# A change to a kernel

A Trainium2 kernel in raw Bass. Each change is traced through the code before it is run; then its result is given, and at the end why.

## The inputs

From the reference program:

~~~python
kernel_name = 'mk_macaron_d1_jaxref_r8_867f2d'
_drawn_inputs = setup_inputs
def setup_inputs(seed: int=0):
    np.random.seed(seed)
    _w = jnp.asarray
    def _L0_attn_setup():
        import jax, jax.numpy as jnp
        import numpy as np
        B, L, D = (2, 256, 128)
        H, HD = (16, 64)
        LD = 32
        key = jax.random.key(seed)
        ks = jax.random.split(key, 6)
        s = lambda fan_in: 1.0 / np.sqrt(fan_in)
        x_bld = jax.random.normal(ks[0], (B, L, D), dtype=jnp.float32)
        Wq = jax.random.normal(ks[1], (D, H, HD), dtype=jnp.float32) * s(D)
        Wkv_down = jax.random.normal(ks[2], (D, LD), dtype=jnp.float32) * s(D)
        Wk_up = jax.random.normal(ks[3], (LD, H, HD), dtype=jnp.float32) * s(LD)
        Wv_up = jax.random.normal(ks[4], (LD, H, HD), dtype=jnp.float32) * s(LD)
        Wout = jax.random.normal(ks[5], (H, HD, D), dtype=jnp.float32) * s(H * HD)
        return {'x_bld': x_bld, 'Wq': Wq, 'Wkv_down': Wkv_down, 'Wk_up': Wk_up, 'Wv_up': Wv_up, 'Wout': Wout}
    _L0_attn_in = _L0_attn_setup()
    def _L0_ffn_setup():
        import jax, jax.numpy as jnp
        import numpy as np
        INT4_QMAX = 7.0
        def simulate_quantize_int4(w):
            scale = jnp.max(jnp.abs(w)) / INT4_QMAX
            q = jnp.clip(jnp.round(w / scale), -8.0, 7.0)
            return q * scale
        key = jax.random.key(seed)
        k_x, k_w, k_bias, k_a, k_b = jax.random.split(key, 5)
        d_in, features, rank = (128, 128, 16)
        x = jax.random.normal(k_x, (4, 1024, d_in), dtype=jnp.float32)
        kernel = jax.random.normal(k_w, (d_in, features), dtype=jnp.float32)
        bias = jax.random.normal(k_bias, (features,), dtype=jnp.float32)
        a = jax.random.normal(k_a, (d_in, rank), dtype=jnp.float32) * (1.0 / np.sqrt(d_in))
        b = jax.random.normal(k_b, (rank, features), dtype=jnp.float32) * 0.01
        return {'x': x, 'kernel': kernel, 'bias': bias, 'a': a, 'b': b}
    _L0_ffn_in = _L0_ffn_setup()
    _d = {'L0_attn_x_bld': _L0_attn_in['x_bld'], 'L0_attn_Wq': _L0_attn_in['Wq'], 'L0_attn_Wkv_down': _L0_attn_in['Wkv_down'], 'L0_attn_Wk_up': _L0_attn_in['Wk_up'], 'L0_attn_Wv_up': _L0_attn_in['Wv_up'], 'L0_attn_Wout': _L0_attn_in['Wout'], 'L0_ffn_kernel': _L0_ffn_in['kernel'], 'L0_ffn_bias': _L0_ffn_in['bias'], 'L0_ffn_a': _L0_ffn_in['a'], 'L0_ffn_b': _L0_ffn_in['b']}
    _x0 = _d['L0_attn_x_bld']
    _d['L0_attn_x_bld'] = jax.random.normal(jax.random.fold_in(jax.random.key(seed), 1), (16, 512, 128), dtype=_x0.dtype)
    del _x0
    return _d
def setup_inputs(seed=0):
    import zlib
    import numpy as np
    out = dict(_drawn_inputs(seed))
    spreads = {}
    factors = {'L0_ffn_a': 8.0, 'L0_ffn_b': 8.0}
    for name, (base, spread) in spreads.items():
        noise = np.random.default_rng([zlib.crc32(name.encode()), seed]).standard_normal(out[name].shape)
        drawn = base * np.exp(spread * noise) if base else spread * noise
        out[name] = jnp.asarray(drawn.astype(out[name].dtype))
    for name, factor in factors.items():
        out[name] = (out[name] * factor).astype(out[name].dtype)
    return out
~~~

## The kernel

This version passes the check below. Parts that the changes do not touch are left out, as marked.

~~~python
from contextlib import ExitStack
import concourse.bass as bass
from concourse import mybir
F32 = mybir.dt.float32
F32R = mybir.dt.float32r
ALU = mybir.AluOpType
ACT = mybir.ActivationFunctionType
AX = mybir.AxisListType
P = 128
B, L, D = 16, 512, 128
H, HD, LD = 16, 64, 32
RANK = 16
TT = L // P
HG = P // LD
G = H // HG
EPS = 1e-5
# ... lines 17 to 37 stand in the diff
           + [(1, u) for u in HALF_UNITS[A_DELAY:]] + [(1, None)])
A_UNITS = len(A_ORDER)
MAX_T = [A_ORDER.index((half, None)) for half in range(2)]
LAST_OF_HALF = [max(v for v, (of, u) in enumerate(A_ORDER) if of == half and u) for half in range(2)]
# ... lines 42 to 50 stand in the diff
def wait_batch(eng, sem, t, off, per, k):
    if isinstance(t, int):
        if t * per + off * per + k > 0:
            eng.wait_ge(sem, t * per + off * per + k)
    else:
# ... lines 56 to 75 stand in the diff
TAIL_AT = [7, 10, 12]
# ... lines 77 to 96 left out
def macaron_block(nc, x, wq, wkv_down, wk_up, wv_up, wout, ffn_w, ffn_bias, ffn_a, ffn_b, out):
    ctx = ExitStack()
    with ctx:
        def sb(name, shape, dt=F32):
            return ctx.enter_context(nc.sbuf_tensor(name, shape, dt))
        def sem(name):
# ... lines 103 to 112 stand in the diff
        b_in = sb("b_in", [RANK, D])
        half_bias = sb("half_bias", [P, D])
        identity = sb("identity", [P, P])
# ... lines 116 to 118 left out
        wq_t = sb("wq_t", [P, H // 2, D])
# ... lines 120 to 150 left out
        xn = sb("xn", [P, TT, D])
        xn_t = sb("xn_t", [P, L])
        x_high = sb("x_high", [P, L], F32R)
# ... lines 154 to 177 stand in the diff
            if t == B - 1 and u >= WIDE_FROM:
                return wide_scores[(u - WIDE_FROM) % len(wide_scores)]
            return (score0, score1)[u % 2]
# ... lines 181 to 203 left out
        qh_made = sem("qh_made")
# ... lines 205 to 207 left out
        q_stacked = [[sem(f"q_stacked{half}{pair}") for pair in range(2)] for half in range(2)]
        keys_landed = sem("keys_landed")
        lat_landed = sem("lat_landed")
        a_full = sem("a_full")
        a_free = sem("a_free")
        max_made = sem("max_made")
        mask_made = sem("mask_made")
        mask_kept = sem("mask_kept")
# ... lines 216 to 222 stand in the diff
        y_free = sem("y_free")
# ... lines 224 to 239 left out
        def wait_batch_alone(eng, sem, t, off, per, k):
            wait_batch(eng, sem, t, off, per, k)
# ... lines 242 to 247 stand in the diff
        def is_first(t):
            return isinstance(t, int) and t == -2
        def front_bank(t, u):
            own = (score0, score1, y_bank, den_bank)
            return own[u - 3] if is_first(t) and 3 <= u < 3 + G else aux
# ... lines 253 to 268 stand in the diff
            sp.dma_start(ffn_in[:], ffn_w).then_inc(ffn_loaded, DMA)
            sp.dma_start(x_in[:, 0], x_tiles[0]).then_inc(x_loaded[0], DMA)
            bias = ffn_bias.rearrange("(o f) -> o f", o=1).broadcast_to([P, D])
            sp.dma_start(half_bias[:], bias).then_inc(bias_loaded, DMA)
# ... lines 273 to 276 left out
            ):
                sp.dma_start(dst, src).then_inc(late_loaded, DMA)
            def one_round(t, par):
                attend, top, prep, end = stages(t)
# ... lines 281 to 288 stand in the diff
                if top:
                    wait_batch_alone(sp, f_free, t, 1, F_UNITS, 9)
                    wait_batch_alone(sp, pv_done, t, -1, STEPS, STEPS)
                    sp.dma_start(lat[1 - par][:], lat_staged[:]).then_inc(lat_landed, DMA)
                if end:
                    wait_batch_alone(sp, x1_saved[1 - par], t, -1, *nth(1 - par))
                    wait_batch_alone(sp, t_free, t, -2, T_UNITS, 1)
                    sp.dma_start(x1_back[:], out_tiles[t - 1]).then_inc(x1_loaded, DMA)
                if not isinstance(t, int) or t + 3 < B:
                    wait_batch_alone(sp, f_normed, t, 1, 2, 1)
                    wait_batch_alone(sp, xb_made, t, 1, 1, 1)
                    sp.dma_start(x_in[:, 1 - par], x_tiles[t + 3]).then_inc(x_loaded[1 - par], DMA)
# ... lines 301 to 322 left out
            sp.wait_ge(out_stored, DMA * B)
            for saved in x1_saved:
                sp.wait_ge(saved, DMA * B // 2)
        @block.gpsimd
        def _(pool):
            nc.gpsimd.memset(identity[:], 0.0).then_inc(const_made, 1)
# ... lines 329 to 331 left out
            pool.wait_ge(const_made, 4)
# ... lines 333 to 370 stand in the diff
                    nc.gpsimd.memset(group_ones[:, of, of::G * TT], 1.0).then_inc(ones_made, 1)
                pool.wait_ge(ones_made, G * TT)
            def one_round(t, par):
                attend, top, prep, end = stages(t)
                front_at = FIRST_FRONT_AT if t == -1 else FRONT_AT
                def scale_and_bias(moments, per, off, mv, var, rstd, shift, chain, links, done):
                    wait_batch_alone(pool, moments, t, off, per, per)
                    nc.gpsimd.tensor_scalar(var, mv[:, :, 1], EPS, None, ALU.add).then_inc(chain, 1)
                    nc.gpsimd.tensor_scalar(shift[:, 0], mv[:, :, 0], -1.0, None, ALU.mult).then_inc(chain, 1)
# ... lines 380 to 383 left out
                def first_rstd(off):
                    wait_batch_alone(pool, f_moments, t, off, 2, 1)
                    nc.gpsimd.tensor_scalar(f_var[:, 0], f_mv[:, 0, :, 1], EPS, None, ALU.add).then_inc(f_pool, 1)
                    nc.gpsimd.tensor_scalar(first_shift[:, 0], f_mv[:, 0, :, 0], -1.0, None, ALU.mult).then_inc(f_pool, 1)
# ... lines 388 to 390 left out
                    nc.gpsimd.tensor_tensor(first_shift[:, 1], first_shift[:, 0], f_rstd[:, 0], ALU.mult).then_inc(f_rstd_made, 1)
                def close_y(i):
# ... lines 393 to 395 left out
                    nc.gpsimd.tensor_tensor(y_norm[:, :, tile], y_sb[:, :, tile], y_norm[:, :, tile],
                                            ALU.mult).then_inc(y_normed, 1)
# ... lines 398 to 404 stand in the diff
                    total = first_probs[g % 2][:, heads, j * P:L]
                    nc.gpsimd.tensor_tensor(total, total, later_probs[j - 1][:, heads], ALU.add).then_inc(added, 1)
# ... lines 407 to 413 left out
                def scale_y(g):
# ... lines 415 to 417 left out
                    nc.gpsimd.tensor_tensor(y_norm[:, g, :], y_sb[:, g, :], y_norm[:, g, :], ALU.mult).then_inc(y_normed, 1)
                for s in range(STEPS):
# ... lines 420 to 423 left out
                    for g in range(G):
                        if attend and end and s == SCALE_AT[g]:
                            scale_y(g)
                    if end and not attend and s == SCALE_AT[0]:
# ... lines 428 to 439 stand in the diff
                                       f_pool, 6, f_rstd_made)
                    if end and s == TAIL_AT[0] + 1:
# ... lines 442 to 444 left out
                    if is_first(t) and s == 0:
                        pool.wait_ge(w_dve, 3)
                        pool.wait_ge(bias_loaded, DMA)
                        nc.gpsimd.tensor_scalar(half_bias[:], half_bias[:], 0.5, None, ALU.mult).then_inc(const_made, 1)
# ... lines 449 to 464 left out
        def _(act):
            for dst, src in ((a_in[:], ffn_a), (b_in[:], ffn_b)):
                act.dma_start(dst, src).then_inc(ffn_loaded, DMA)
            for dst, src in (
                (wq_in[:], wq.rearrange("d h k -> d (h k)")),
                (wk_in[:], wk_up.rearrange("c h k -> c (h k)")),
# ... lines 471 to 480 stand in the diff
            act.wait_ge(x_loaded[0], DMA)
# ... lines 482 to 484 left out
            last.then_inc(f_normed, 1)
# ... lines 486 to 507 stand in the diff
                    wait_batch(act, y_normed, t, off - 1, G, g + 1)
                    nc.scalar.activation(y_sb[:, g, :], y_bank[:], ACT.Copy).then_inc(y_free, 1)
# ... lines 510 to 533 left out
                for s in range(STEPS):
# ... lines 535 to 538 left out
                    if end and s - 1 == TAIL_AT[1]:
                        wait_batch(act, t_full, t, -1, T_UNITS, 2)
                        nc.scalar.activation(xn3_t[:], aux[:], ACT.Copy).then_inc(t_free, 1)
                    if prep and s - 1 in front_at:
                        u = front_at.index(s - 1)
                        wait_batch(act, f_full, t, 2, F_UNITS, u + 1)
                        if u == 0:
                            nc.scalar.activation(xn_t[:], front_bank(t, u)[:], ACT.Copy).then_inc(f_free, 1)
# ... lines 547 to 549 left out
                        elif u == 2:
                            nc.scalar.activation(x_high[:], front_bank(t, u)[:], ACT.Copy).then_inc(xh_made, 1)
# ... lines 552 to 560 stand in the diff
                            nc.scalar.activation(lat_staged[:].rearrange("p i c -> p (i c)"), front_bank(t, u)[:, 0:TT * LD],
                                                 ACT.Copy).then_inc(f_free, 1)
# ... lines 563 to 583 left out
        def _(pe):
# ... lines 585 to 597 left out
            def query_products():
                pe.wait_ge(w_dve, 4)
                for j in range(H // 2):
                    for odd in range(2):
                        rows = slice(odd * HD, (odd + 1) * HD)
# ... lines 603 to 605 left out
            def value_products():
# ... lines 607 to 612 left out
                for j in range(H // 2):
                    for odd, o_bank in enumerate((y_bank, den_bank)):
                        rows = slice(odd * HD, (odd + 1) * HD)
                        e, g = (2 * j + odd) % HG, (2 * j + odd) // HG
                        last = nc.tensor.matmul(o_bank[e * LD:(e + 1) * LD, g * D:(g + 1) * D], wv_t[rows, j, :],
                                                wout_in[rows, j, :], start=True, stop=True)
                last.then_inc(w_pe, 1)
# ... lines 620 to 632 stand in the diff
                            pe.wait_ge(a_free, B * A_UNITS)
# ... lines 634 to 645 stand in the diff
                        wait_batch(pe, y_free, t, off, G, g)
                    for e in range(HG):
# ... lines 648 to 650 left out
                def weigh_ones(off, s):
# ... lines 652 to 657 left out
                        stay_busy_by_columns(BUSY[0])
# ... lines 659 to 665 stand in the diff
                                                    probs_of(s)[:, e, (i - j) * P:(i - j + 1) * P],
                                                    start=(g == 0 and j == DEN_PARTS[0] and i == j),
                                                    stop=(g == G - 1 and j == DEN_PARTS[-1] and i == TT - 1))
# ... lines 669 to 705 stand in the diff
                    bank = front_bank(t, u)
# ... lines 707 to 710 left out
                    if is_first(t) and u == 4 + G:
                        pe.wait_ge(late_loaded, 5 * DMA)
# ... lines 713 to 743 left out
                def tail_waits(u):
# ... lines 745 to 748 left out
                    elif u == 0:
                        pe.wait_ge(f_free, F_UNITS * B)
# ... lines 751 to 763 stand in the diff
                        if attend:
# ... lines 765 to 849 left out
        def _(dve):
# ... lines 851 to 899 left out
            def keep_values():
# ... lines 901 to 903 left out
                for odd, o_bank in enumerate((y_bank, den_bank)):
                    for e in (odd, odd + 2):
                        rows = slice(e * LD, (e + 1) * LD)
                        last = nc.vector.tensor_copy(w_out[rows].rearrange("p g o -> p (g o)"), o_bank[rows, :])
                last.then_inc(w_dve, 1)
            def one_round(t, par):
                attend, top, prep, end = stages(t)
# ... lines 911 to 915 left out
                def moments(stats, mv, chain, per, k, off, done):
                    wait_batch_alone(dve, chain, t, off, per, k)
                    for i in range(TT):
                        last = nc.vector.bn_aggr(mv[:, i, :], stats[:, i, :])
# ... lines 920 to 954 stand in the diff
                            nc.vector.tensor_tensor(total, total, later_probs[j - 1][:, heads], ALU.add).then_inc(added, 1)
                def next_statistics():
                    wait_batch(dve, x_loaded[1 - par], t, 3, *nth(1 - par))
# ... lines 958 to 995 left out
                for s in range(STEPS):
# ... lines 997 to 1033 left out
                        statistics(x2, t_stats, t_dve)
                        moments(t_stats, t_mv, t_dve, 1, 1, -1, t_moments)
# ... lines 1036 to 1042 stand in the diff
                        low = keys_staged[LD:2 * LD, :]
                        nc.vector.tensor_tensor(low, front_bank(t, 3 + G)[LD:2 * LD, :], low.bitcast(F32),
# ... lines 1045 to 1086 left out
~~~

## The check

Each version is built for the chip and then run in the instruction-level simulator with its race detector on. The run must end, and the outputs must be finite and agree with the reference within bounds. A version can fail by a data race, a semaphore race, a deadlock, NaN or inf, wrong values, a read of memory that it has not written, or a refusal by the build. The simulator fills memory that was never written with NaN and refuses most reads of bytes that still belong to an earlier tile.

## Change 1, to the kernel above

~~~diff
--- before.py
+++ after.py
@@ -17,21 +17,33 @@
 QMAX = 7.0
 ROUND = 1.5 * 2.0 ** 23
 KS = 3 * LD
-QUINT = 5
-MASK_ROWS = -(-P // QUINT)
-STEP_BITS = 26
+TRIO = 3
+HALF_TILE = P // 2
+SUB = L // HALF_TILE
+MASK_ROWS = -(-HALF_TILE // TRIO)
+STEP_BITS = 52
+CLEAR_BITS = 20
 KC = KS + MASK_ROWS
 KM = KC + 1
-KEY_BLOCKS = 8
-MASK_STEPS = 2 * QUINT + 8 + 2 * TT
-DIAG_BLOCK = [5, 6, 0, 4]
-PLAIN_BLOCK = [1, 2, 3, 7]
+REGION = 8
+STRIPS = REGION * (TT - 1) + 2 * TT + 2
+HIDDEN = [(REGION + 2) * j + 3 for j in range(TT)]
+SEEN = [slice(REGION * j + 2 * (1 - half), (REGION + 2) * j + 3 - half) for j in range(TT) for half in range(2)]
+OWN = [slice((REGION + 2) * j + 2, (REGION + 2) * j + 4) if half == 0 else slice(REGION * j, REGION * j + 2)
+       for j in range(TT) for half in range(2)]
+LATER = [slice(REGION * (TT - 1) + 2 * j + 2, REGION * (TT - 1) + 2 * j + 4) for j in range(TT - 1)]
+PLACES = [(0, REGION, 0, 2, 2, TT), (2, REGION + 2, 0, 2, 1, TT), (REGION + 2, REGION, 0, 0, 2, TT - 1),
+          (2 * REGION + 4, REGION, 2, 0, 2, TT - 2), (3 * REGION + 6, REGION, 4, 0, 2, TT - 3)]
+MASK_CHAIN = TRIO + 2 + 2 + TRIO + 1 + 2 + 1
+MASK_STEPS = MASK_CHAIN + 2 * 4
 F_UNITS = 9
 HALF = H // 2
 RING = 3
-MAX_TILES = HALF * TT
-HALF_UNITS = ([unit for h in (0, 4, 2, 6) for unit in (
-    [(h, 3)], [(h, 2), (h, 0)], [(h + 1, 3)], [(h + 1, 2), (h + 1, 0)], [(h, 1), (h + 1, 1)])])
+PAIRS = HALF // 2
+MAX_ROWS = PAIRS * SUB
+HALF_UNITS = ([unit for p in (0, 2) for unit in (
+    [(p, 7)], [(p, 6), (p, 0)], [(p, 5), (p, 1)], [(p, 4), (p, 2)],
+    [(p + 1, 7)], [(p + 1, 6), (p + 1, 0)], [(p + 1, 5), (p + 1, 1)], [(p + 1, 4), (p + 1, 2)], [(p, 3), (p + 1, 3)])])
 PAIR_UNITS = len(HALF_UNITS) // 2
 A_DELAY = 4
 A_ORDER = ([(0, u) for u in HALF_UNITS] + [(1, u) for u in HALF_UNITS[:A_DELAY]] + [(0, None)]
@@ -42,9 +54,9 @@
 T_UNITS = 3
 EARLY_MASKS = 2
 STEPS = G * TT
-SHARED = [L // (L - P * j) for j in range(TT)]
-SHARED = [n - n % 2 if n > 1 else 1 for n in SHARED]
-GROUP_SCORES = sum(HG // n for n in SHARED)
+PARTS_OF = [[None, (0, 1), (1, 1), (2, 1), (3, 1)], [None, (0, 2), (2, 2)], [None, (0, 4)], [None]]
+PART_AT = [[0, 1, 2, 3, 3], [0, 1, 2], [0, 2], [0]]
+GROUP_SCORES = sum(len(parts) for parts in PARTS_OF)
 SCORES = G * GROUP_SCORES
 DMA = 16
 Q_DMAS = 3 * HG // 2
@@ -56,20 +68,21 @@
         eng.wait_ge(sem, t * per + (off * per + k))
 def nth(par):
     return DMA // 2, DMA - DMA // 2 * par
-A_AT = [[], [0], [0, 3, 4, 5], [2], [0, 1, 2, 2, 4], [0, 4], [1], [2, 5], [1, 1, 2], [0, 2, 4, 5], [0, 2, 3, 5], [], [0, 2, 2, 3], [3, 5], [0, 0, 2, 5], [0, 0, 0, 3]]
-assert sum(len(at) for at in A_AT) == A_UNITS - 1 and len(A_AT) == STEPS
-FIRST_A_AT = [[], [0], [0, 3, 4, 5], [2], [0, 1, 2, 2, 4], [0, 4], [1], [2, 5], [1, 1, 2], [0, 2, 4, 5], [0, 2, 3, 5], [], [0, 2, 2, 3], [3, 5], [0, 0, 2, 5], [0, 0, 0, 3]]
+A_AT = [[], [0], [0, 3, 4, 5], [2], [0, 1, 2, 4], [0, 4], [1], [2, 5], [1, 1, 2], [0, 2, 4, 5], [0, 2, 3, 5], [], [0, 2, 3], [3, 5], [0, 0, 5], [0, 0, 3]]
+FIRST_A_AT = A_AT
 assert [sum(len(at) for at in table) for table in (A_AT, FIRST_A_AT)] == [A_UNITS - 1] * 2
-assert len(FIRST_A_AT) == STEPS
+assert len(A_AT) == len(FIRST_A_AT) == STEPS
 def units_at(t):
     return FIRST_A_AT if t == -1 else A_AT
 def units_of(t, s):
     table = units_at(t)
     first = sum(len(at) for at in table[:s])
     return list(range(first, first + len(table[s])))
-def score_unit(s, e):
+def score_unit(s, k):
     g, j = divmod(s, TT)
-    return g * GROUP_SCORES + sum(HG // n for n in SHARED[:j]) + e // SHARED[j]
+    return g * GROUP_SCORES + sum(len(parts) for parts in PARTS_OF[:j]) + k
+def scores_by(s):
+    return score_unit(s, len(PARTS_OF[s % TT]) - 1) + 1
 FRONT_AT = [0, 1, 4, 5, 8, 9, 11, 13, 14]
 FIRST_FRONT_AT = [0, 1, 4, 5, 8, 9, 11, 13, 14]
 MASK_AT = [1, 4, 7, 10]
@@ -103,10 +116,12 @@
             return ctx.enter_context(nc.semaphore(name))
         x_tiles = x.rearrange("b (i p) d -> b p i d", p=P)
         out_tiles = out.rearrange("b (i p) d -> b p i d", p=P)
-        wq_in = sb("wq_in", [P, H * HD])
-        wk_in = sb("wk_in", [LD, H * HD])
-        wv_in = sb("wv_in", [LD, H * HD])
-        wout_in = sb("wout_in", [P, H // 2, D])
+        y_sb = sb("y_sb", [P, G, L])
+        y_norm = sb("y_norm", [P, G, L])
+        wq_in = y_norm[:, 0:2].rearrange("p g l -> p (g l)")
+        wout_in = y_norm[:, 2:4].rearrange("p g (e o) -> p (g e) o", o=D)
+        wk_in = y_sb[0:LD, 0:2].rearrange("p g l -> p (g l)")
+        wv_in = y_sb[0:LD, 2:4].rearrange("p g l -> p (g l)")
         wkv3 = sb("wkv3", [P, 3, LD])
         ffn_in = sb("ffn_in", [P, D])
         a_in = sb("a_in", [P, RANK])
@@ -154,24 +169,22 @@
         x_low = sb("x_low", [P, L], F32R)
         xn3 = sb("xn3", [P, TT, D])
         xn3_t = sb("xn3_t", [P, L])
-        q_high = sb("q_high", [P, G, L], F32R)
-        q_low = sb("q_low", [P, G, L], F32R)
+        q_high = sb("q_high", [P, G // 2, SUB, 2, HALF_TILE], F32R)
+        q_low = sb("q_low", [P, G // 2, SUB, 2, HALF_TILE], F32R)
         lat_staged = sb("lat_staged", [P, TT, LD])
         keys_staged = sb("keys_staged", [KS, L], F32R)
-        q_stack = [sb(f"q_stack{i}", [KM, H, L], F32R) for i in range(2)]
-        keys = [sb(f"keys{i}", [KM, KEY_BLOCKS, P], F32R) for i in range(2)]
+        q_stack = [sb(f"q_stack{i}", [KM, H // 2, SUB, 2, HALF_TILE], F32R) for i in range(2)]
+        keys = [sb(f"keys{i}", [KM, STRIPS, HALF_TILE], F32R) for i in range(2)]
         lat = [sb(f"lat{i}", [P, TT, LD]) for i in range(2)]
-        maxima = sb("maxima", [P, H * TT])
-        block_max = sb("block_max", [P, H, TT])
-        max_t = [sb(f"max_t{i}", [HALF * TT, P], F32R) for i in range(2)]
+        maxima = sb("maxima", [P, 2, PAIRS, SUB])
+        strip_max = sb("strip_max", [P, 2, 3, PAIRS, SUB])
+        max_t = [sb(f"max_t{i}", [MAX_ROWS, P], F32R) for i in range(2)]
         first_probs = [sb(f"first_probs{i}", [P, HG, L]) for i in range(2)]
         later_probs = [sb(f"later_probs{j}", [P, HG, L - P * j]) for j in range(1, TT)]
         den_inv = sb("den_inv", [P, P])
-        y_sb = sb("y_sb", [P, G, L])
-        y_norm = sb("y_norm", [P, G, L])
         banks = [ctx.enter_context(nc.psum_tensor(f"bank{i}", [P, L], F32)) for i in range(8)]
-        mask_q = first_probs[0][KS:KC, 0, 0:P]
-        mask_k = first_probs[1][KS:KC, 0, 0:P]
+        mask_q = first_probs[0][KS:KC, 0, 0:HALF_TILE]
+        mask_k = first_probs[1][KS:KC, 0, 0:HALF_TILE]
         ring, (aux, score0, score1, y_bank, den_bank) = banks[:RING], banks[RING:]
         wide_scores = [*ring, score1, score0]
         def score_bank(t, u):
@@ -216,7 +229,6 @@
         max_landed = [sem("max_landed0"), sem("max_landed1")]
         s_full = sem("s_full")
         exp_done = sem("exp_done")
-        p_ready = sem("p_ready")
         pv_done = sem("pv_done")
         added = sem("added")
         den_done = sem("den_done")
@@ -242,6 +254,8 @@
             eng.sem_inc(waits_passed, 1)
         def probs_of(s):
             return later_probs[s % TT - 1] if s % TT else first_probs[s // TT % 2]
+        def max_bank(t, v):
+            return ring[(t * A_UNITS + v) % RING]
         def stages(t):
             known = isinstance(t, int)
             return [not known or 0 <= t + off < B for off in (0, 1, 2, -1)]
@@ -253,16 +267,21 @@
         def rounds(eng, one_round):
             for t in range(-2, B + 1):
                 one_round(t, t % 2)
+        def strips(par, rows, of):
+            return keys[par][0:rows, of, :].rearrange("r s k -> r (s k)")
+        def every(strip_tile, first, step, at_once, count):
+            at = strip_tile[:, first:first + at_once, :]
+            return bass.AP(at.tensor, at.offset, [at.ap[0], [step * HALF_TILE, count], [1, at_once * HALF_TILE]])
         def stack_head(eng, par, half, e):
-            g0 = 2 * half
             for part, src in enumerate((q_high, q_high, q_low)):
-                dst = q_stack[par][part * LD:(part + 1) * LD, g0 * HG:(g0 + 2) * HG, :]
-                dst = dst.rearrange("c (g e) l -> c g e l", e=HG)[:, :, e, :]
-                eng.dma_start(dst.bitcast(F32), src[e * LD:(e + 1) * LD, g0:g0 + 2, :].bitcast(F32)).then_inc(q_stacked[half][e // 2], DMA)
+                dst = q_stack[par][part * LD:(part + 1) * LD, half * PAIRS + e].rearrange("c w o q -> c (w o q)")
+                eng.dma_start(dst.bitcast(F32), src[e * LD:(e + 1) * LD, half].rearrange("c w o q -> c (w o q)").bitcast(F32)
+                              ).then_inc(q_stacked[half][e // 2], DMA)
         def place_keys(eng, par):
-            staged = keys_staged[:].rearrange("c (b k) -> c b k", k=P).bitcast(F32)
-            for to, of in ((slice(1, 5), slice(0, 4)), (slice(5, 7), slice(0, 2)), (slice(0, 8, 7), slice(2, 4))):
-                eng.dma_start(keys[par][0:KS, to, :].bitcast(F32), staged[:, of, :]).then_inc(keys_landed, DMA)
+            staged = keys_staged[:].rearrange("c (b k) -> c b k", k=HALF_TILE).bitcast(F32)
+            for to, step, of, of_step, at_once, count in PLACES:
+                eng.dma_start(every(keys[par][0:KS].bitcast(F32), to, step, at_once, count),
+                              every(staged, of, of_step, at_once, count)).then_inc(keys_landed, DMA)
         block = ctx.enter_context(nc.Block())
         @block.sync
         def _(sp):
@@ -281,8 +300,8 @@
                 front_at = FIRST_FRONT_AT if t == -1 else FRONT_AT
                 def place_max(half):
                     wait_batch_alone(sp, a_free, t, 1 - half, A_UNITS, MAX_T[half] + 1)
-                    dst = q_stack[(1 + half + par) % 2][KC:KM, half * HALF:(half + 1) * HALF, :]
-                    sp.dma_start(dst.rearrange("o h (i q) -> o (h i) q", q=P).bitcast(F32),
+                    dst = q_stack[(1 + half + par) % 2][KC:KM, half * PAIRS:(half + 1) * PAIRS]
+                    sp.dma_start(dst.rearrange("o p w e q -> o (p w) (e q)").bitcast(F32),
                                  max_t[half][:].bitcast(F32)).then_inc(max_landed[half], DMA)
                 if attend:
                     place_max(1)
@@ -333,38 +352,45 @@
             nc.gpsimd.affine_select(out=identity[:], in_=identity[:], compare_op=ALU.not_equal, fill=1.0, base=0,
                                     pattern=[[-1, P]], channel_multiplier=1).then_inc(const_made, 1)
             pool.wait_ge(const_made, 5)
-            for r in range(QUINT):
-                nc.gpsimd.memset(mask_q[:, r::QUINT], 2.0 ** (STEP_BITS * (2 - r))).then_inc(mask_made, 1)
-            pool.wait_ge(mask_made, QUINT)
+            for a in range(TRIO):
+                nc.gpsimd.memset(mask_q[:, a::TRIO], 2.0 ** (STEP_BITS * (1 - a))).then_inc(mask_made, 1)
+            pool.wait_ge(mask_made, TRIO)
             nc.gpsimd.affine_select(out=mask_q, in_=mask_q, compare_op=ALU.is_ge, fill=0.0, base=0,
-                                    pattern=[[1, P]], channel_multiplier=-QUINT).then_inc(mask_made, 1)
-            pool.wait_ge(mask_made, QUINT + 1)
-            nc.gpsimd.affine_select(out=mask_q, in_=mask_q, compare_op=ALU.is_ge, fill=0.0, base=QUINT - 1,
-                                    pattern=[[-1, P]], channel_multiplier=QUINT).then_inc(mask_made, 1)
-            pool.wait_ge(mask_made, QUINT + 2)
+                                    pattern=[[1, HALF_TILE]], channel_multiplier=-TRIO).then_inc(mask_made, 1)
+            pool.wait_ge(mask_made, TRIO + 1)
+            nc.gpsimd.affine_select(out=mask_q, in_=mask_q, compare_op=ALU.is_ge, fill=0.0, base=TRIO - 1,
+                                    pattern=[[-1, HALF_TILE]], channel_multiplier=TRIO).then_inc(mask_made, 1)
+            pool.wait_ge(mask_made, TRIO + 2)
             def mask_keys():
-                base = QUINT + 2
+                base = TRIO + 2
                 pool.wait_ge(xb_made, 1)
                 for i in range(2):
                     nc.gpsimd.memset(keys[i][KS:KM].bitcast(F32), 1.0).then_inc(mask_made, 1)
-                for r in range(QUINT):
-                    nc.gpsimd.memset(mask_k[:, r::QUINT], -2.0 ** (STEP_BITS * (r - 2) - 6)).then_inc(mask_made, 1)
-                pool.wait_ge(mask_made, base + 2 + QUINT)
-                nc.gpsimd.affine_select(out=mask_k, in_=mask_k, compare_op=ALU.is_ge, fill=-2.0 ** 74, base=QUINT - 1,
-                                        pattern=[[-1, P]], channel_multiplier=QUINT).then_inc(mask_made, 1)
-                pool.wait_ge(mask_made, base + 3 + QUINT)
+                for a in range(TRIO):
+                    nc.gpsimd.memset(mask_k[:, a::TRIO],
+                                     -2.0 ** (STEP_BITS * (a - 2) + CLEAR_BITS)).then_inc(mask_made, 1)
+                pool.wait_ge(mask_made, base + 2 + TRIO)
+                nc.gpsimd.affine_select(out=mask_k, in_=mask_k, compare_op=ALU.is_ge, fill=-2.0 ** (STEP_BITS + CLEAR_BITS),
+                                        base=TRIO - 1, pattern=[[-1, HALF_TILE]],
+                                        channel_multiplier=TRIO).then_inc(mask_made, 1)
+                pool.wait_ge(mask_made, base + 3 + TRIO)
             def place_masks():
-                base = QUINT + 2
+                base = TRIO + 2
                 pool.wait_ge(f_rstd_made, 2)
                 for i in range(2):
                     nc.gpsimd.memset(keys[i][KS:KC].bitcast(F32), 0.0).then_inc(mask_made, 1)
-                pool.wait_ge(mask_made, base + 5 + QUINT)
+                pool.wait_ge(mask_made, base + 5 + TRIO)
                 nc.gpsimd.affine_select(out=mask_k, in_=mask_k, compare_op=ALU.is_ge, fill=0.0, base=0,
-                                        pattern=[[1, P]], channel_multiplier=-QUINT).then_inc(mask_made, 1)
-                pool.wait_ge(mask_made, base + 6 + QUINT)
+                                        pattern=[[1, HALF_TILE]], channel_multiplier=-TRIO).then_inc(mask_made, 1)
+                pool.wait_ge(mask_made, MASK_CHAIN)
                 for i in range(2):
-                    for block in DIAG_BLOCK:
-                        nc.gpsimd.tensor_copy(keys[i][KS:KC, block, :], mask_k).then_inc(mask_made, 1)
+                    nc.gpsimd.memset(every(keys[i][0:KS], HIDDEN[0], REGION + 2, 1, TT).bitcast(F32), 0.0).then_inc(mask_made, 1)
+                    nc.gpsimd.memset(every(keys[i][KS:KC], HIDDEN[0], REGION + 2, 1, TT).bitcast(F32),
+                                     -2.0 ** (STEP_BITS + CLEAR_BITS)).then_inc(mask_made, 1)
+                    for first, step in ((1, REGION), (2, REGION + 2)):
+                        nc.gpsimd.tensor_copy(every(keys[i][KS:KC], first, step, 1, TT),
+                                              mask_k[:, None, :].broadcast_to([MASK_ROWS, TT, HALF_TILE])
+                                              ).then_inc(mask_made, 1)
                 pool.wait_ge(mask_made, MASK_STEPS)
             def select_rows():
                 for of in range(G * TT):
@@ -398,7 +424,7 @@
                 def add_probs(off, g, j, part):
                     turn = PARTS * (g * len(ADDED) + ADDED.index(j)) + part
                     wait_batch(pool, pv_done, t, off, STEPS, g * TT + 1)
-                    wait_batch(pool, p_ready, t, off, STEPS, g * TT + j + 1)
+                    wait_batch(pool, exp_done, t, off, SCORES, scores_by(g * TT + j))
                     if j != ADDED[0]:
                         wait_batch(pool, added, t, off, PARTS * G * len(ADDED), turn - PARTS + 1)
                     heads = slice(part * HG // PARTS, (part + 1) * HG // PARTS)
@@ -428,12 +454,6 @@
                         close_y(0)
                         close_y(2)
                     adds(s, 0)
-                    if attend:
-                        n = min(P, L)
-                        wait_batch_alone(pool, exp_done, t, 0, SCORES, score_unit(s, HG - 1) + 1)
-                        diag = probs_of(s)[:, :, 0:n]
-                        nc.gpsimd.affine_select(out=diag, in_=diag, compare_op=ALU.is_ge, fill=0.0, base=0,
-                                                pattern=[[0, HG], [1, n]], channel_multiplier=-1).then_inc(p_ready, 1)
                     if prep and s == front_at[1] + 1:
                         wait_batch(pool, f_normed, t, 1, 2, 2)
                         scale_and_bias(f_moments, 2, 2, f_mv[:, 1], f_var[:, 1], f_rstd[:, 1], f_shift,
@@ -471,10 +491,10 @@
             ):
                 act.dma_start(dst, src).then_inc(w_loaded, DMA)
             def mask_queries(i, g):
-                heads = q_stack[i][KS:KC, g * HG:(g + 1) * HG, :].rearrange("r h (i q) -> r (h i) q", q=P)
-                nc.scalar.activation(heads, mask_q[:, None, :].broadcast_to([MASK_ROWS, HG * TT, P]),
+                heads = q_stack[i][KS:KC, 2 * g:2 * (g + 1)].rearrange("r p w e q -> r (p w e) q")
+                nc.scalar.activation(heads, mask_q[:, None, :].broadcast_to([MASK_ROWS, HG * SUB, HALF_TILE]),
                                      ACT.Copy).then_inc(mask_kept, 1)
-            act.wait_ge(mask_made, QUINT + 2)
+            act.wait_ge(mask_made, TRIO + 2)
             for g in range(EARLY_MASKS):
                 mask_queries(0, g)
             act.wait_ge(f_rstd_made, 1)
@@ -486,22 +506,27 @@
             def one_round(t, par):
                 attend, top, prep, end = stages(t)
                 front_at = FIRST_FRONT_AT if t == -1 else FRONT_AT
-                def exp(s, e):
-                    n, heads = L - P * (s % TT), SHARED[s % TT]
-                    if e % heads:
-                        return
-                    u = score_unit(s, e)
+                def exp(s, at):
+                    g, j = divmod(s, TT)
+                    for k, part in enumerate(PARTS_OF[j]):
+                        if PART_AT[j][k] == at:
+                            exp_part(s, g, j, k, part)
+                def exp_part(s, g, j, k, part):
+                    n, u = L - P * j, score_unit(s, k)
                     wait_batch(act, s_full, t, 0, SCORES, u + 1)
-                    g, j = divmod(s, TT)
-                    if e == 0:
+                    if k == 0:
                         wait_batch(act, pv_done, t, 0, STEPS, s - TT + 1)
                         if j in ADDED:
                             wait_batch(act, added, t, 0, PARTS * G * len(ADDED),
                                        PARTS * ((g - 1) * len(ADDED) + ADDED.index(j) + 1))
                         else:
                             wait_batch(act, den_done, t, 0, 2 * G, 2 * g - 1 if j else 2 * g - 2)
-                    nc.scalar.activation(probs_of(s)[:, e:e + heads, 0:n],
-                                         score_bank(t, u)[:, 0:heads * n].rearrange("p (e q) -> p e q", e=heads),
+                    if part is None:
+                        out, heads, cols = probs_of(s)[:, :, 0:P], HG, P
+                    else:
+                        (e, heads), cols = part, n - P
+                        out = probs_of(s)[:, e:e + heads, P:n]
+                    nc.scalar.activation(out, score_bank(t, u)[:, 0:heads * cols].rearrange("p (e q) -> p e q", e=heads),
                                          ACT.Exp).then_inc(exp_done, 1)
                 def read_y(off, g):
                     wait_batch(act, pv_done, t, off, STEPS, TT * (g + 1))
@@ -552,9 +577,12 @@
                         elif 3 <= u < 3 + G:
                             for stacked in q_stacked[(u - 3) // 2]:
                                 wait_batch(act, stacked, t, 2, Q_DMAS * DMA, 0)
-                            nc.scalar.activation(q_high[:, u - 3, :], front_bank(t, u)[:], ACT.Copy).then_inc(qh_made, 1)
+                            g = u - 3
+                            nc.scalar.activation(q_high[:, g // 2, :, g % 2, :],
+                                                 front_bank(t, u)[:].rearrange("p (w q) -> p w q", q=HALF_TILE),
+                                                 ACT.Copy).then_inc(qh_made, 1)
                         elif u == 3 + G:
-                            wait_batch(act, keys_landed, t, 2, DMA, 0)
+                            wait_batch(act, keys_landed, t, 2, len(PLACES) * DMA, 0)
                             nc.scalar.activation(keys_staged[:], front_bank(t, u)[0:KS, :], ACT.Copy).then_inc(kh_made, 1)
                         elif u == 4 + G:
                             wait_batch(act, lat_landed, t, 2, DMA, 0)
@@ -620,13 +648,15 @@
             def one_round(t, par):
                 attend, top, prep, end = stages(t)
                 front_at = FIRST_FRONT_AT if t == -1 else FRONT_AT
-                def score(s, e):
+                def score(s, at):
                     g, j = divmod(s, TT)
-                    n, heads = L - P * j, SHARED[j]
-                    if e % heads:
-                        return
-                    u = score_unit(s, e)
-                    if e == 0 and j == 0 and g % 2 == 0:
+                    for k, part in enumerate(PARTS_OF[j]):
+                        if PART_AT[j][k] == at:
+                            score_part(s, g, j, k, part)
+                def score_part(s, g, j, k, part):
+                    n, u = L - P * j, score_unit(s, k)
+                    bank = score_bank(t, u)
+                    if k == 0 and j == 0 and g % 2 == 0:
                         wait_batch(pe, max_landed[g // 2], t, 0, DMA, DMA)
                     if t == B - 1 and u >= WIDE_FROM:
                         if u == WIDE_FROM:
@@ -634,12 +664,22 @@
                         wait_batch(pe, exp_done, t, 0, SCORES, u - len(wide_scores) + 1)
                     else:
                         wait_batch(pe, exp_done, t, 0, SCORES, u - 1)
-                    first = g * HG + e
-                    nc.tensor.matmul(score_bank(t, u)[:, 0:heads * n], keys[par][:, PLAIN_BLOCK[j], :],
-                                     q_stack[par][:, first:first + heads, j * P:L], start=True, stop=True).then_inc(s_full, 1)
+                    pair, of = g // 2 * PAIRS, g % 2
+                    if part is None:
+                        for half in range(2):
+                            w = 2 * j + half
+                            out = bank[:].rearrange("p (e q) -> p e q", e=HG)[:, :, half * HALF_TILE:(half + 1) * HALF_TILE]
+                            last = nc.tensor.matmul(out, strips(par, KM, OWN[w]), q_stack[par][:, pair:pair + HG, w, of, :],
+                                                    start=True, stop=True)
+                    else:
+                        e, heads = part
+                        last = nc.tensor.matmul(bank[:, 0:heads * (n - P)], strips(par, KM, LATER[j]),
+                                                q_stack[par][:, pair + e:pair + e + heads, 2 * (j + 1):SUB, of, :],
+                                                start=True, stop=True)
+                    last.then_inc(s_full, 1)
                 def weigh_latents(off, s):
                     g, j = divmod(s, TT)
-                    wait_batch(pe, p_ready, t, off, STEPS, s + 1)
+                    wait_batch(pe, exp_done, t, off, SCORES, scores_by(s))
                     if s == 0:
                         wait_batch(pe, lat_landed, t, off, DMA, DMA)
                     if j == 0:
@@ -659,7 +699,7 @@
                     if j == 0:
                         wait_batch(pe, added, t, off, PARTS * G * len(ADDED), PARTS * (g + 1) * len(ADDED))
                     else:
-                        wait_batch(pe, p_ready, t, off, STEPS, s + 1)
+                        wait_batch(pe, exp_done, t, off, SCORES, scores_by(s))
                     for i in range(j, TT):
                         for e in range(HG):
                             last = nc.tensor.matmul(den_bank[e * LD:(e + 1) * LD, 0:P], group_ones[:, g * TT + i, :],
@@ -669,37 +709,29 @@
                     last.then_inc(den_done, 1)
                 def max_unit(v):
                     half, unit = A_ORDER[v]
-                    off, bank = 1, ring[v % RING]
-                    if v == MAX_T[1]:
-                        off = 0
+                    off = 0 if v == MAX_T[1] else 1
+                    bank = max_bank(t + off, v)
                     wait_batch(pe, a_free, t, off, A_UNITS, v - RING + 1)
                     if unit is None:
                         wait_batch(pe, max_made, t, off, 2, half + 1)
-                        nc.tensor.transpose(bank[0:MAX_TILES, 0:P], maxima[:, half * MAX_TILES:(half + 1) * MAX_TILES],
+                        nc.tensor.transpose(bank[0:MAX_ROWS, 0:P], maxima[:, half].rearrange("q p w -> q (p w)"),
                                             identity[:]).then_inc(a_full, 1)
                         return
                     if unit in (HALF_UNITS[0], HALF_UNITS[PAIR_UNITS]):
                         wait_batch(pe, q_stacked[half][HALF_UNITS.index(unit) // PAIR_UNITS], t, 1, Q_DMAS * DMA, Q_DMAS * DMA)
                     if v == 0:
-                        wait_batch(pe, keys_landed, t, 1, 3 * DMA, 3 * DMA)
+                        wait_batch(pe, keys_landed, t, 1, len(PLACES) * DMA, len(PLACES) * DMA)
                         if isinstance(t, int) and t == -1:
                             pe.wait_ge(mask_kept, G)
-                            pe.wait_ge(mask_made, 2 * QUINT + 8 + TT)
+                            pe.wait_ge(mask_made, MASK_STEPS)
                         if t == 0:
                             pe.wait_ge(mask_kept, 2 * G)
                     col = 0
-                    for h, j in unit:
-                        if j == 0:
-                            blocks = slice(DIAG_BLOCK[0], DIAG_BLOCK[0] + 1)
-                        elif j == 1:
-                            blocks = slice(PLAIN_BLOCK[0], DIAG_BLOCK[1] + 1, DIAG_BLOCK[1] - PLAIN_BLOCK[0])
-                        elif j == 2:
-                            blocks = slice(DIAG_BLOCK[2], PLAIN_BLOCK[1] + 1)
-                        else:
-                            blocks = slice(PLAIN_BLOCK[0], DIAG_BLOCK[3] + 1)
-                        n = P * (j + 1)
-                        last = nc.tensor.matmul(bank[:, col:col + n], q_stack[1 - par][0:KC, half * HALF + h, j * P:(j + 1) * P],
-                                                keys[1 - par][0:KC, blocks, :], start=True, stop=True)
+                    for p, w in unit:
+                        n = HALF_TILE * (w + 1)
+                        queries = q_stack[1 - par][0:KC, half * PAIRS + p, w].rearrange("r e q -> r (e q)")
+                        last = nc.tensor.matmul(bank[:, col:col + n], queries, strips(1 - par, KC, SEEN[w]),
+                                                start=True, stop=True)
                         col += n
                     last.then_inc(a_full, 1)
                 def front_unit(u):
@@ -751,13 +783,13 @@
                 def stay_busy(n):
                     pe.wait_ge(exp_done, B * SCORES)
                     for _ in range(n):
-                        nc.tensor.matmul(score1[:, 0:L // 2], identity[:], wq_in[:, 0:L // 2], start=True, stop=True)
+                        nc.tensor.matmul(score1[:, 0:L // 2], identity[:], wq_t[:, 0:2, :], start=True, stop=True)
                 def stay_busy_by_columns(n):
                     pe.wait_ge(exp_done, B * SCORES)
                     for i in range(n):
                         for e in range(HG):
                             nc.tensor.matmul(score1[e * LD:(e + 1) * LD, 0:L], identity[:, e * LD:(e + 1) * LD],
-                                             wq_in[:, 0:L], start=True, stop=True)
+                                             wq_t[:, 0:4, :], start=True, stop=True)
                 def project_out(i):
                     if i == 0:
                         tail_waits(0)
@@ -920,35 +952,37 @@
                     last.then_inc(done, 1)
                 def max_unit(v):
                     half, unit = A_ORDER[v]
-                    off, bank = 1, ring[v % RING]
-                    if v == MAX_T[1]:
-                        off = 0
+                    off = 0 if v == MAX_T[1] else 1
+                    bank = max_bank(t + off, v)
                     wait_batch(dve, a_full, t, off, A_UNITS, v + 1)
                     if unit is None:
                         wait_batch(dve, max_landed[half], t, 1 - half, DMA, 0)
-                        nc.vector.tensor_scalar(max_t[half][:], bank[0:MAX_TILES, 0:P], -1.0, None, ALU.mult).then_inc(a_free, 1)
+                        nc.vector.tensor_scalar(max_t[half][:], bank[0:MAX_ROWS, 0:P], -1.0, None, ALU.mult).then_inc(a_free, 1)
                         return
-                    h, j = half * HALF + unit[0][0], unit[0][1]
-                    if j == 3:
-                        out, seg = maxima[:, h * TT + j:h * TT + j + 1], bank[:]
-                    elif j == 2:
-                        out, seg = block_max[:, h, :], bank[:].rearrange("q (b k) -> q b k", k=P)
+                    p, w = unit[0]
+                    if w == 7:
+                        out, strip = maxima[:, half, p, w:w + 1], L
+                    elif w == 3:
+                        out, strip = maxima[:, half, p:p + 2, w], (w + 1) * HALF_TILE
                     else:
-                        out, seg = maxima[:, h * TT + j:(h + 2) * TT:TT], bank[:].rearrange("q (e k) -> q e k", e=2)
-                    nc.vector.tensor_reduce(out, seg, AX.X, ALU.max).then_inc(a_free, 1)
+                        strip = P if w == 5 else HALF_TILE
+                        out = strip_max[:, half, 6 - w, p, 0:L // strip]
+                    nc.vector.tensor_reduce(out, bank[:].rearrange("q (b k) -> q b k", k=strip), AX.X,
+                                            ALU.max).then_inc(a_free, 1)
                     if v == LAST_OF_HALF[half]:
-                        heads = slice(half * HALF, (half + 1) * HALF)
-                        rows = maxima[:].rearrange("q (h j) -> q h j", j=TT)
                         wait_batch(dve, a_free, t, 1, A_UNITS, v + 1)
-                        nc.vector.tensor_reduce(rows[:, heads, 2], block_max[:, heads, 0:3], AX.X, ALU.max)
-                        nc.vector.tensor_copy(rows[:, heads, 0], block_max[:, heads, 3]).then_inc(max_made, 1)
+                        for of, first, end in ((0, 0, 7), (1, 0, 3), (2, 0, 5), (2, 5, 8)):
+                            w = (6, 5, 4)[of] if first == 0 else 2
+                            nc.vector.tensor_reduce(maxima[:, half, :, w], strip_max[:, half, of, :, first:end], AX.X, ALU.max)
+                        nc.vector.tensor_copy(maxima[:, half, :, 0], strip_max[:, half, 0, :, 7])
+                        nc.vector.tensor_copy(maxima[:, half, :, 1], strip_max[:, half, 1, :, 3]).then_inc(max_made, 1)
                 def last_adds(s):
                     for j, part, step in LAST_ADD_AT:
                         if (s - step) % TT == 0 and t + (0 if s >= step else -1) == B - 1:
                             off, g = (0, (s - step) // TT) if s >= step else (-1, (s - step + STEPS) // TT)
                             turn = PARTS * (g * len(ADDED) + ADDED.index(j)) + part
                             wait_batch(dve, pv_done, t, off, STEPS, g * TT + 1)
-                            wait_batch(dve, p_ready, t, off, STEPS, g * TT + j + 1)
+                            wait_batch(dve, exp_done, t, off, SCORES, scores_by(g * TT + j))
                             wait_batch(dve, added, t, off, PARTS * G * len(ADDED), turn - PARTS + 1)
                             heads = slice(part * HG // PARTS, (part + 1) * HG // PARTS)
                             total = first_probs[g % 2][:, heads, j * P:L]
@@ -1036,7 +1070,9 @@
                     if prep and s - 1 in front_at[3:3 + G]:
                         g = front_at.index(s - 1) - 3
                         wait_batch(dve, qh_made, t, 2, G, g + 1)
-                        nc.vector.tensor_tensor(q_low[:, g, :], front_bank(t, 3 + g)[:], q_high[:, g, :].bitcast(F32),
+                        nc.vector.tensor_tensor(q_low[:, g // 2, :, g % 2, :],
+                                                front_bank(t, 3 + g)[:].rearrange("p (w q) -> p w q", q=HALF_TILE),
+                                                q_high[:, g // 2, :, g % 2, :].bitcast(F32),
                                                 ALU.subtract).then_inc(f_free, 1)
                     if prep and s == front_at[3 + G] + 1:
                         wait_batch(dve, kh_made, t, 2, 1, 1)
~~~

### Trace

1. Hunks in order.
- Constants: 64-query sub-tiles (SUB 8), 34 key strips, MASK_ROWS 22, KC 118, KM 119, new HALF_UNITS, PARTS_OF, PART_AT.
- A_AT: 37 entries. `score_unit` is reworked, `scores_by` is new.
- Buffers: wq_in and wout_in alias y_norm, wk_in and wv_in alias y_sb; q_high, q_low, q_stack, keys, maxima are reshaped; strip_max replaces block_max; mask_q and mask_k are 64 wide.
- Semaphores: p_ready goes; keys_landed gets five DMAs per batch.
- Helpers: `max_bank`, `strips`, `every`, `stack_head`, `place_keys`, `place_max`.
- Pool: mask construction; the diagonal affine_select is removed.
- ACT, PE, DVE: score, exp, max, q_high and q_low layouts, filler matmuls.

2. Do the strips hold the keys that are read? PLACES, with 64-key blocks: (0,8,0,2,2,4) gives strips 0,1←0,1; 8,9←2,3; 16,17←4,5; 24,25←6,7. (2,10,0,2,1,4) gives 2←0, 12←2, 22←4, 32←6. (10,8,0,0,2,3) gives 10,11 / 18,19 / 26,27←0,1. (20,8,2,0,2,2) gives 20,21 / 28,29←2,3. (30,8,4,0,2,1) gives 30,31←4,5. HIDDEN is 3, 13, 23, 33. SEEN: w=0 reads strip 2; w=1 reads 0,1; w=2 reads 10..12; w=5 reads 16..21; w=7 reads 24..31. Each is exactly w+1 blocks. OWN for w=0 is 2,3 and for w=1 is 0,1; LATER is 26,27 / 28,29 / 30,31. Strips 4..7, 14 and 15 get no keys, but no slice names them, so no NaN is read.

3. Mask arithmetic. Query i has 2^(52(1-a)) in row i//3, with a=i%3. Key k in that row's group has -2^(52(b-2)+20); later keys have -2^72, earlier ones 0. Product inside a group: b=a gives -2^-32, b=a+1 gives -2^20, b=a+2 gives -2^72, and b<a is negligible. Later groups and hidden strips give between -2^20 and -2^124. Each query has one non-zero row, so the sum stays finite, and Exp turns it into 0. Rows KS:KC are zeroed before the diagonal and hidden writes, so plain strips add 0.

4. mask_made counts: 3+1+1=5; mask_keys 2+3 gives 10 (`base + 2 + TRIO`), select 11; place_masks memsets 13 (`base + 5 + TRIO`), select 14, equal to MASK_CHAIN. Then four instructions per buffer: 22 = MASK_STEPS. Could PE read an unfinished strip? At t=-1, v=0 it does `pe.wait_ge(mask_made, MASK_STEPS)`, which covers both buffers. The hidden memsets and place_keys name disjoint strips. New Pool operands stay in SBUF and start at partitions 0 or 96.

5. Query layout. q_high is written at `[:, g // 2, :, g % 2, :]`; stack_head copies `src[e*LD.., half]`, 1024 contiguous elements, into `half * PAIRS + e`. Score reads `pair + e, w, of` with pair=4(g//2), of=g%2: the same head. mask_queries covers pairs 2g, 2g+1, so 32 runs of 64; g=0..3 fills all eight. Q_DMAS is 6: two heads by three parts, as before.

6. Score and exp units. Parts per j are 5, 3, 2, 1, so GROUP_SCORES is 11; the old 4+4+2+1 is also 11. PART_AT has an entry for each. j=0: own tile 4×128=512 columns, then four times 384; j=1: 2×256; j=2: 4×128. All fit one bank. The own tile takes two matmuls, both `start=True`, into alternating 64-column runs. Does the second start destroy the first? The Trainium skill's PSUM page says first_mm clears only bits, not data, and nothing accumulates afterwards. `last.then_inc(s_full, 1)` sits on the second; matmuls complete in program order. Exp's shapes `[:, :, 0:P]` and `[:, e:e + heads, P:n]` match.

7. Could the doubled entry at j=0, at=3 stall? Unit 4 waits exp_done ≥ its index less one, so units up to 2 must be done; PE is never asked for its own unit's exp. The call loops are left out, but unit order is the same on both engines.

8. The removed select also held p_ready. Its users: weigh_latents, weigh_ones, add_probs and last_adds. Each now waits `scores_by(s)`, which is `score_unit(s, last) + 1`: 5, 8, 10, 11 for group 0. Exps increment in ACT order, so all of that step's probabilities are written. Adds into first_probs still wait pv_done for g*TT+1. No reader is left unguarded among printed lines.

9. Max units. Column totals: 512; 448+64; 384+128; 320+192; 256+256. Eighteen units per half, A_UNITS=38, and the A_AT lengths run 1,5,6,10,12,13,15,18,22,26,26,29,31,34,37: the assert holds. 38 is not a multiple of RING: would bank reuse break across batches? `max_bank(t + off, v)` rotates by global index, used by both PE and DVE, and the a_free wait for v-RING+1 counts the same global index, so the unit three earlier is finished.

10. DVE reductions: w=6 yields eight 64-wide maxima, 0..6 for w=6 and 7 for w=0; w=5 yields four 128-wide, the fourth for w=1; w=4 yields eight, 5..7 for w=2. The final loop and copies pick exactly these. All strip_max inputs are ordered by `wait_batch(dve, a_free, t, 1, A_UNITS, v + 1)` at v=17 and 36. w=7 and w=3 write maxima directly. The transpose gives 32 rows (p w) by (e q), and place_max uses that order.

11. Aliased weights: are they overwritten before use? PE products on wq_in, wk_in, wv_in and wout_in belong to setup. value_products writes y_bank, which the first latent products also need, and den_bank; y_sb is written only after pv_done in `read_y`, and PE completes in order. Where value_products is called is left out. stay_busy now reads wq_t, whose slices hold 256 and 512 columns, avoiding the alias after y_norm is overwritten.

12. keys_staged rewrite: ACT waits `len(PLACES) * DMA` per batch, so all five DMAs must land before the next batch's stage; PE waits the same total. No later batch can make up the count early.

13. Space: 16384 B freed by aliases, keys grow 9216 B, strip_max 256 B more. Net smaller.

14. Build legality: `every` builds a `bass.AP` from `at.tensor`. Does it keep the bitcast to F32? place_keys bitcasts first; if the type were lost, a float32r destination on a hardware queue would be a cast, which the DMA page gives to GpSimd only. The constructor is not printed, so no fault follows. LATER's moving operand has three free dims, within a 4-D pattern.

15. Weighing: no printed line yields a fault. The riskiest new access is the ring bank crossing batches with 38 units, closed by `max_bank(t + off, v)` against the a_free count; the residual risk is the rebuilt access pattern and unseen call sites. The forecast is a pass.

Verdict before the run: it passes the check (chance of passing: 77 in 100).

### Result

The version passed the check.

## Why change 1 passed

A near version failed with a data race:

~~~text
PsumBankConflict: PSUM bank conflict (core 0): PE WRITE(bank1) and the earlier DVE READ(bank1) both use PSUM bank 1, partitions 0-31, and nothing orders them: the earlier instruction is DVE instruction #131 and engine PE is only synchronized with DVE instructions through #130.
Prior Instruction I-13366 : DVE TensorScalarPtr wait:S[a_full]>=38 out=[dt.float32r@max_t1_set:[[128, 32], [1, 128]]] in=[dt.float32@bank1_set:[[512, 32], [1, 128]], -1] op0=AluOpType.mult reverse0=False op1=AluOpType.bypass reverse1=False apply_transpose=False is_tensor_scalar_addr=False is_scalar_tensor_tensor=False is_tensor_tensor_scan=False negate_second_output=False  update:S[a_free]++1
[cut]
~~~

From that version to this one:

~~~diff
--- before.py
+++ after.py
@@ -255,4 +255,6 @@
         def probs_of(s):
             return later_probs[s % TT - 1] if s % TT else first_probs[s // TT % 2]
+        def max_bank(t, v):
+            return ring[(t * A_UNITS + v) % RING]
         def stages(t):
             known = isinstance(t, int)
@@ -708,7 +710,6 @@
                 def max_unit(v):
                     half, unit = A_ORDER[v]
-                    off, bank = 1, ring[v % RING]
-                    if v == MAX_T[1]:
-                        off = 0
+                    off = 0 if v == MAX_T[1] else 1
+                    bank = max_bank(t + off, v)
                     wait_batch(pe, a_free, t, off, A_UNITS, v - RING + 1)
                     if unit is None:
@@ -952,7 +953,6 @@
                 def max_unit(v):
                     half, unit = A_ORDER[v]
-                    off, bank = 1, ring[v % RING]
-                    if v == MAX_T[1]:
-                        off = 0
+                    off = 0 if v == MAX_T[1] else 1
+                    bank = max_bank(t + off, v)
                     wait_batch(dve, a_full, t, off, A_UNITS, v + 1)
                     if unit is None:
~~~

The easiest place to break was the bank rotation of the max units across batches. Before the change `A_UNITS` was 42, a multiple of `RING` = 3, so `ring[v % RING]` continued evenly from one batch to the next. Now each half has 18 units plus one transpose, so `A_UNITS` is 38, and 38 % 3 = 2.

The guard `wait_batch(pe, a_free, t, off, A_UNITS, v - RING + 1)` only promises that the unit three earlier in global order has been read. With `ring[v % RING]`, v = 37 sits in bank 1, and so does v = 1 of the next batch, two units later. That write waits for 38 + 1 - 2 = 37 releases, which leaves v = 37 out.

The message fits: the DVE `TensorScalarPtr` waits `a_full>=38`, reads 32 rows of bank1 into max_t1, and PE is synchronized only through #130, one short of #131. The PE instruction is not named; v = 1 of the next batch is likely.

`return ring[(t * A_UNITS + v) % RING]`, called with `t + off` on both PE and DVE, puts that write, global unit 39, in bank 0, last used by unit 36, which the 37 releases cover. The rule comes from the code's count and from the message.

On a chip. No chip run of this version is shown, and a pass in the simulator leaves that open.

The trace in hindsight. Step 9 decided it: it asked whether 38, not a multiple of `RING`, breaks bank reuse across batches, and closed that with `max_bank` and the shared a_free count. That is the near version's fault.

Step 13 is false: "strip_max 256 B more". strip_max holds 2*3*4*8 = 192 floats, 768 B, and replaces block_max of 64 floats, 256 B, so it adds 512 B. The net is still a saving, 16384 - 9216 - 512 = 6656 B.

Step 11 rested on left-out lines for the order of the setup products, and step 7 on left-out call loops. The pass settles for the simulator the doubt of step 14 over the type that `every` builds, and the aliased weights of step 11.

To carry over. When a change alters the number of units per batch that rotate over a ring of PSUM banks, check that the count is a multiple of the ring; if it is not, index the ring on both engines by the same global count that the release wait uses, or make that wait cover the last reader of the bank being rewritten.
